# First raw-engine version of the fused DLRM tower: row gathers, per-sample Gram matrices, pair extraction and a three-layer MLP, synchronised by hand over four superblocks

A Trainium2 kernel in raw Bass, reviewed for correctness before it was run.

## The reference

~~~python
import numpy as np
import jax
import jax.numpy as jnp
def _softmax(x, axis=-1):
    return jax.nn.softmax(x, axis=axis)
def _gelu(x):
    return jax.nn.gelu(x, approximate=True)
def _silu(x):
    return jax.nn.silu(x)
def _sigmoid(x):
    return jax.nn.sigmoid(x)
def _layernorm(x, axis=-1, eps=1e-05):
    m = jnp.mean(x, axis=axis, keepdims=True)
    v = jnp.var(x, axis=axis, keepdims=True)
    return (x - m) / jnp.sqrt(v + eps)
def _scatter_add(tgt, idx, src, axis=0):
    return tgt.at[idx].add(src)
def _segment_sum(src, seg, n):
    return jax.ops.segment_sum(src, seg, n)
kernel_name = 'mk_dlrm_tower_d1_rec_r8_f6bb90'
def setup_inputs(seed: int=0):
    np.random.seed(seed)
    _w = jnp.asarray
    def _rec_inputs():
        import jax
        import jax.numpy as jnp
        _tk = jax.random.key(seed)
        ids = jnp.stack([jax.random.randint(jax.random.fold_in(_tk, 200 + f), (2048,), 0, v, jnp.int32) for f, v in enumerate([1000, 12500, 1000, 125000, 1250, 1000, 1000, 12500, 1000, 1000, 1250, 12500, 1000, 12500, 1000, 1250, 1000, 1000, 1250, 1000, 1000, 1000, 12500, 1000, 1250, 1000])], axis=1)
        tbl_0 = 0.05 * jax.random.normal(jax.random.fold_in(_tk, 500 + 0), (1000, 128), jnp.float32)
        tbl_1 = 0.05 * jax.random.normal(jax.random.fold_in(_tk, 500 + 1), (12500, 128), jnp.float32)
        tbl_2 = 0.05 * jax.random.normal(jax.random.fold_in(_tk, 500 + 2), (1000, 128), jnp.float32)
        tbl_3 = 0.05 * jax.random.normal(jax.random.fold_in(_tk, 500 + 3), (125000, 128), jnp.float32)
        tbl_4 = 0.05 * jax.random.normal(jax.random.fold_in(_tk, 500 + 4), (1250, 128), jnp.float32)
        tbl_5 = 0.05 * jax.random.normal(jax.random.fold_in(_tk, 500 + 5), (1000, 128), jnp.float32)
        tbl_6 = 0.05 * jax.random.normal(jax.random.fold_in(_tk, 500 + 6), (1000, 128), jnp.float32)
        tbl_7 = 0.05 * jax.random.normal(jax.random.fold_in(_tk, 500 + 7), (12500, 128), jnp.float32)
        tbl_8 = 0.05 * jax.random.normal(jax.random.fold_in(_tk, 500 + 8), (1000, 128), jnp.float32)
        tbl_9 = 0.05 * jax.random.normal(jax.random.fold_in(_tk, 500 + 9), (1000, 128), jnp.float32)
        tbl_10 = 0.05 * jax.random.normal(jax.random.fold_in(_tk, 500 + 10), (1250, 128), jnp.float32)
        tbl_11 = 0.05 * jax.random.normal(jax.random.fold_in(_tk, 500 + 11), (12500, 128), jnp.float32)
        tbl_12 = 0.05 * jax.random.normal(jax.random.fold_in(_tk, 500 + 12), (1000, 128), jnp.float32)
        tbl_13 = 0.05 * jax.random.normal(jax.random.fold_in(_tk, 500 + 13), (12500, 128), jnp.float32)
        tbl_14 = 0.05 * jax.random.normal(jax.random.fold_in(_tk, 500 + 14), (1000, 128), jnp.float32)
        tbl_15 = 0.05 * jax.random.normal(jax.random.fold_in(_tk, 500 + 15), (1250, 128), jnp.float32)
        tbl_16 = 0.05 * jax.random.normal(jax.random.fold_in(_tk, 500 + 16), (1000, 128), jnp.float32)
        tbl_17 = 0.05 * jax.random.normal(jax.random.fold_in(_tk, 500 + 17), (1000, 128), jnp.float32)
        tbl_18 = 0.05 * jax.random.normal(jax.random.fold_in(_tk, 500 + 18), (1250, 128), jnp.float32)
        tbl_19 = 0.05 * jax.random.normal(jax.random.fold_in(_tk, 500 + 19), (1000, 128), jnp.float32)
        tbl_20 = 0.05 * jax.random.normal(jax.random.fold_in(_tk, 500 + 20), (1000, 128), jnp.float32)
        tbl_21 = 0.05 * jax.random.normal(jax.random.fold_in(_tk, 500 + 21), (1000, 128), jnp.float32)
        tbl_22 = 0.05 * jax.random.normal(jax.random.fold_in(_tk, 500 + 22), (12500, 128), jnp.float32)
        tbl_23 = 0.05 * jax.random.normal(jax.random.fold_in(_tk, 500 + 23), (1000, 128), jnp.float32)
        tbl_24 = 0.05 * jax.random.normal(jax.random.fold_in(_tk, 500 + 24), (1250, 128), jnp.float32)
        tbl_25 = 0.05 * jax.random.normal(jax.random.fold_in(_tk, 500 + 25), (1000, 128), jnp.float32)
        _rk = jax.random.fold_in(_tk, 7)
        r_dense_output = -0.000520686 + 1.00062 * jax.random.normal(jax.random.fold_in(_rk, 101), (2048, 128), jnp.float32)
        W_top1 = 0.0405887 * jax.random.normal(jax.random.fold_in(_tk, 801), (607, 512), jnp.float32)
        W_top2 = 0.0441942 * jax.random.normal(jax.random.fold_in(_tk, 802), (512, 256), jnp.float32)
        W_top3 = 0.0625 * jax.random.normal(jax.random.fold_in(_tk, 803), (256, 1), jnp.float32)
        b_top1 = jnp.zeros((512,), jnp.float32)
        b_top2 = jnp.zeros((256,), jnp.float32)
        return (r_dense_output, ids, tbl_0, tbl_1, tbl_2, tbl_3, tbl_4, tbl_5, tbl_6, tbl_7, tbl_8, tbl_9, tbl_10, tbl_11, tbl_12, tbl_13, tbl_14, tbl_15, tbl_16, tbl_17, tbl_18, tbl_19, tbl_20, tbl_21, tbl_22, tbl_23, tbl_24, tbl_25, W_top1, b_top1, W_top2, b_top2, W_top3)
    r_dense_output, ids, tbl_0, tbl_1, tbl_2, tbl_3, tbl_4, tbl_5, tbl_6, tbl_7, tbl_8, tbl_9, tbl_10, tbl_11, tbl_12, tbl_13, tbl_14, tbl_15, tbl_16, tbl_17, tbl_18, tbl_19, tbl_20, tbl_21, tbl_22, tbl_23, tbl_24, tbl_25, W_top1, b_top1, W_top2, b_top2, W_top3 = _rec_inputs()
    def _L0_rec_setup():
        import jax, jax.numpy as jnp
        import numpy as np
        B, NUM_SPARSE, D = (2048, 26, 128)
        key = jax.random.key(seed)
        k1, k2 = jax.random.split(key)
        dense_output = jax.random.normal(k1, (B, D), dtype=jnp.float32)
        embeddings = jax.random.normal(k2, (B, NUM_SPARSE, D), dtype=jnp.float32)
        return {'dense_output': dense_output, 'embeddings': embeddings}
    _L0_rec_all = _L0_rec_setup()
    _L0_rec_in = {k: v for k, v in _L0_rec_all.items() if k in ()}
    del _L0_rec_all
    return {'r_dense_output': r_dense_output, 'ids': ids, 'tbl_0': tbl_0, 'tbl_1': tbl_1, 'tbl_2': tbl_2, 'tbl_3': tbl_3, 'tbl_4': tbl_4, 'tbl_5': tbl_5, 'tbl_6': tbl_6, 'tbl_7': tbl_7, 'tbl_8': tbl_8, 'tbl_9': tbl_9, 'tbl_10': tbl_10, 'tbl_11': tbl_11, 'tbl_12': tbl_12, 'tbl_13': tbl_13, 'tbl_14': tbl_14, 'tbl_15': tbl_15, 'tbl_16': tbl_16, 'tbl_17': tbl_17, 'tbl_18': tbl_18, 'tbl_19': tbl_19, 'tbl_20': tbl_20, 'tbl_21': tbl_21, 'tbl_22': tbl_22, 'tbl_23': tbl_23, 'tbl_24': tbl_24, 'tbl_25': tbl_25, 'W_top1': W_top1, 'b_top1': b_top1, 'W_top2': W_top2, 'b_top2': b_top2, 'W_top3': W_top3}
def reference(r_dense_output, ids, tbl_0, tbl_1, tbl_2, tbl_3, tbl_4, tbl_5, tbl_6, tbl_7, tbl_8, tbl_9, tbl_10, tbl_11, tbl_12, tbl_13, tbl_14, tbl_15, tbl_16, tbl_17, tbl_18, tbl_19, tbl_20, tbl_21, tbl_22, tbl_23, tbl_24, tbl_25, W_top1, b_top1, W_top2, b_top2, W_top3):
    import jax
    import jax.numpy as jnp
    def _L0_rec_ref(dense_output, embeddings):
        import jax, jax.numpy as jnp
        import numpy as np
        B, NUM_SPARSE, D = (2048, 26, 128)
        combined = jnp.concatenate([dense_output[:, None, :], embeddings], axis=1)
        interactions = jnp.einsum('bfd,bgd->bfg', combined, combined)
        F = combined.shape[1]
        iu, ju = jnp.triu_indices(F, k=1)
        interactions_flat = interactions[:, iu, ju]
        return jnp.concatenate([dense_output, interactions_flat], axis=1)
    e = jnp.stack([tbl_0[ids[:, 0]], tbl_1[ids[:, 1]], tbl_2[ids[:, 2]], tbl_3[ids[:, 3]], tbl_4[ids[:, 4]], tbl_5[ids[:, 5]], tbl_6[ids[:, 6]], tbl_7[ids[:, 7]], tbl_8[ids[:, 8]], tbl_9[ids[:, 9]], tbl_10[ids[:, 10]], tbl_11[ids[:, 11]], tbl_12[ids[:, 12]], tbl_13[ids[:, 13]], tbl_14[ids[:, 14]], tbl_15[ids[:, 15]], tbl_16[ids[:, 16]], tbl_17[ids[:, 17]], tbl_18[ids[:, 18]], tbl_19[ids[:, 19]], tbl_20[ids[:, 20]], tbl_21[ids[:, 21]], tbl_22[ids[:, 22]], tbl_23[ids[:, 23]], tbl_24[ids[:, 24]], tbl_25[ids[:, 25]]], axis=1)
    z = _L0_rec_ref(r_dense_output, e)
    z = z.reshape(z.shape[0], -1)
    h = jnp.concatenate([z, r_dense_output], axis=1)
    h = jnp.maximum(h @ W_top1 + b_top1, 0.0)
    h = jnp.maximum(h @ W_top2 + b_top2, 0.0)
    y = h @ W_top3
    return y
_drawn_inputs = setup_inputs
def setup_inputs(seed=0):
    import zlib
    import numpy as np
    out = dict(_drawn_inputs(seed))
    spreads = {'b_top1': (0.0, 0.1), 'b_top2': (0.0, 0.1)}
    factors = {}
    for name, (base, spread) in spreads.items():
        noise = np.random.default_rng([zlib.crc32(name.encode()), seed]).standard_normal(out[name].shape)
        drawn = base * np.exp(spread * noise) if base else spread * noise
        out[name] = jnp.asarray(drawn.astype(out[name].dtype))
    for name, factor in factors.items():
        out[name] = (out[name] * factor).astype(out[name].dtype)
    return out
~~~

## The kernel

A first version; none has passed the check yet.

The kernel runs the whole tower in fp32 on one core, in four superblocks of 512 samples, each made of four 128-sample tiles. Embedding rows are gathered and transposed on the tensor engine. Each sample's 27x27 Gram matrix is a small matmul placed in one of four 32-partition strips, and the upper triangle is turned back to feature-major for the MLP. The two copies of the dense vector are folded by adding their weight rows. VectorE and ScalarE split the PSUM evacuation by bank, and explicit semaphores order everything.

~~~python
import concourse.bass as bass
from concourse import mybir
from contextlib import ExitStack
def dlrm_tower_kernel(nc, dense, ids, tables, w_top1, b_top1, w_top2, b_top2, w_top3, out):
    fp32 = mybir.dt.float32
    i32 = mybir.dt.int32
    ALU = mybir.AluOpType
    ACT = mybir.ActivationFunctionType
    P = 128
    NT = len(tables)
    F = NT + 1
    D = dense.shape[1]
    B = dense.shape[0]
    J, Q = 4, 32
    TILES = 4
    SB = B // (P * TILES)
    N = P * TILES
    GROUPS = [range(g, min(g + 4, F)) for g in range(0, F, 4)]
    NG = len(GROUPS)
    QB = 16
    NP = F * (F - 1) // 2
    ZC = 3
    ZP = NP // ZC
    OFF = [f * (F - 1) - f * (f - 1) // 2 for f in range(F)]
    VF = [range(f, min(f + 4, F - 1)) for f in range(0, F - 1, 4)]
    H1, H2 = w_top1.shape[1], w_top2.shape[1]
    M1, M2 = H1 // P, H2 // P
    ctx = ExitStack()
    with ctx:
        def sb_(name, shape, dt=fp32):
            return ctx.enter_context(nc.sbuf_tensor(name, shape, dt))
        def sem(name):
            return ctx.enter_context(nc.semaphore(name))
        idx = [sb_(f"idx{s}", [P, NT], i32) for s in range(2)]
        emb = [sb_(f"emb{s}", [P, F, D]) for s in range(2)]
        embT = [sb_(f"embT{s}", [P, P * F + 32 - F]) for s in range(2)]
        denseT = sb_("denseT", [P, J, TILES * Q])
        gram = sb_("gram", [P, F, TILES * Q])
        pairs = sb_("pairs", [P, J, NP])
        pairsT = sb_("pairsT", [ZP, ZC, N])
        h1 = sb_("h1", [P, M1, N])
        h2 = sb_("h2", [P, M2, N])
        y = sb_("y", [1, N])
        w1z = sb_("w1z", [ZP, ZC, H1])
        w1a = sb_("w1a", [P, H1])
        w1b = sb_("w1b", [P, H1])
        w1d = sb_("w1d", [P, H1])
        w2 = sb_("w2", [P, M1, H2])
        w3 = sb_("w3", [P, M2])
        b1 = sb_("b1", [P, M1])
        b2 = sb_("b2", [P, M2])
        ident = sb_("ident", [P, P])
        def banks(name, n):
            return [ctx.enter_context(nc.psum_tensor(f"{name}{i}", [P, 512], fp32)) for i in range(n)]
        tp = banks("tp", 2)
        gp = banks("gp", 2)
        vp = banks("vp", 2)
        mp = banks("mp", 2)
        s_const = sem("s_const")
        s_idc = sem("s_idc")
        s_w = sem("s_w")
        s_w1d = sem("s_w1d")
        s_idx = [sem(f"s_idx{s}") for s in range(2)]
        s_dense = [sem(f"s_dense{s}") for s in range(2)]
        s_emb = [[sem(f"s_emb{s}_{g}") for g in range(NG)] for s in range(2)]
        tp_full = [sem(f"tp_full{b}") for b in range(2)]
        tp_free = [sem(f"tp_free{b}") for b in range(2)]
        gp_full = [sem(f"gp_full{b}") for b in range(2)]
        gp_free = [sem(f"gp_free{b}") for b in range(2)]
        vp_full = [sem(f"vp_full{b}") for b in range(2)]
        vp_free = [sem(f"vp_free{b}") for b in range(2)]
        mp_full = [sem(f"mp_full{b}") for b in range(2)]
        mp_free = [sem(f"mp_free{b}") for b in range(2)]
        s_y = sem("s_y")
        s_out = sem("s_out")
        TP_USES = TILES * NG // 2
        GP_USES = TILES
        VP_BATCHES = len(VF) + ZC
        VP_USES = VP_BATCHES // 2
        MP_USES = [M1 // 2 + M2 // 2 + 1, M1 // 2 + M2 // 2]
        assert TILES * NG % 2 == 0 and VP_BATCHES % 2 == 0 and P * TILES * SB == B
        def wait(eng, semaphore, value):
            if not isinstance(value, int) or value > 0:
                eng.wait_ge(semaphore, value)
        def wait_turned(eng, sb, t, g):
            n = t * NG + g
            wait(eng, tp_full[n % 2], sb * TP_USES + n // 2 + 1)
        block = ctx.enter_context(nc.Block())
        @block.sync
        def _(sp):
            def tile(sb, t):
                s = t % 2
                wait_turned(sp, sb, t - 2, NG - 1)
                row = sb * N + t * P
                sp.dma_start(idx[s][:, :], ids[bass.ds(row, P), :]).then_inc(s_idx[s], 16)
                sp.dma_start(emb[s][:, 0, :], dense[bass.ds(row, P), :]).then_inc(s_dense[s], 16)
            def superblock(sb):
                for t in range(TILES):
                    tile(sb, t)
            sp.dma_start(idx[0][:, :], ids[0:P, :]).then_inc(s_idx[0], 16)
            sp.dma_start(emb[0][:, 0, :], dense[0:P, :]).then_inc(s_dense[0], 16)
            sp.dma_start(idx[1][:, :], ids[P:2 * P, :]).then_inc(s_idx[1], 16)
            sp.dma_start(emb[1][:, 0, :], dense[P:2 * P, :]).then_inc(s_dense[1], 16)
            sp.dma_start(w1a[:, :], w_top1[0:D, :]).then_inc(s_w, 16)
            sp.dma_start(w1b[:, :], w_top1[D + NP:, :]).then_inc(s_w, 16)
            sp.dma_start(w1z[:, :, :], w_top1[D:D + NP, :].rearrange("(c p) n -> p c n", p=ZP)).then_inc(s_w, 16)
            sp.dma_start(w2[:, :, :], w_top2.rearrange("(k p) n -> p k n", p=P)).then_inc(s_w, 16)
            sp.dma_start(w3[:, :], w_top3).then_inc(s_w, 16)
            sp.dma_start(b1[:, :], b_top1).then_inc(s_w, 16)
            sp.dma_start(b2[:, :], b_top2).then_inc(s_w, 16)
            for t in range(2, TILES):
                tile(0, t)
            with sp.Fori(1, SB) as sb:
                superblock(sb)
        W_LOADED = 7 * 16
        @block.gpsimd
        def _(pool):
            nc.gpsimd.memset(ident[:, :], 0.0).then_inc(s_idc, 1)
            for s in range(2):
                nc.gpsimd.memset(embT[s][:, P * F:], 0.0).then_inc(s_const, 1)
            pool.wait_ge(s_idc, 1)
            nc.gpsimd.affine_select(out=ident[:, :], in_=ident[:, :], compare_op=ALU.not_equal, fill=1.0,
                                    base=0, pattern=[[-1, P]], channel_multiplier=1).then_inc(s_const, 1)
            turned = [pool.alloc_register(f"turned{b}") for b in range(2)]
            for b in range(2):
                pool.reg_mov(turned[b], 1)
            def superblock(sb):
                for t in range(TILES):
                    s = t % 2
                    pool.wait_ge(s_idx[s], sb * 32 + (t // 2 + 1) * 16)
                    for g, vectors in enumerate(GROUPS):
                        if not isinstance(sb, int) or t >= 2:
                            b = (t * NG + g) % 2
                            pool.wait_ge(tp_full[b], turned[b])
                            pool.reg_add(turned[b], turned[b], 1)
                        for f in vectors:
                            if f:
                                nc.gpsimd.indirect_dma_start(
                                    emb[s][:, f, :], None, tables[f - 1],
                                    bass.IndirectOffsetOnAxis(ap=idx[s][:, f - 1:f], axis=0),
                                ).then_inc(s_emb[s][g], 16)
            superblock(0)
            with pool.Fori(1, SB) as sb:
                superblock(sb)
        def embT_of(s, g):
            v = GROUPS[g]
            return embT[s][:, 0:P * F].rearrange("p (b f) -> p f b", f=F)[:, v[0]:v[-1] + 1, :]
        def tp_of(b, g):
            return tp[b][:, 0:len(GROUPS[g]) * P].rearrange("p (f b) -> p f b", b=P)
        def evacuate(eng, copy, sb, mine, vmine):
            for t in range(TILES):
                s = t % 2
                for g in range(NG):
                    n = t * NG + g
                    b = n % 2
                    if not mine(n):
                        continue
                    eng.wait_ge(tp_full[b], sb * TP_USES + n // 2 + 1)
                    if g == 0:
                        copy(denseT[:, :, t * Q:(t + 1) * Q],
                             tp[b][:, 0:P].rearrange("p (j q) -> p j q", q=Q))
                    copy(embT_of(s, g), tp_of(b, g)).then_inc(tp_free[b], 1)
                for b in range(2):
                    if vmine == b:
                        eng.wait_ge(gp_full[b], sb * GP_USES + t + 1)
                        at = t * Q + b * QB
                        copy(gram[:, :, :].rearrange("p f r -> p r f")[:, at:at + QB, :],
                             gp[b][:, 0:QB * F].rearrange("p (q f) -> p q f", f=F)).then_inc(gp_free[b], 1)
            for k, vectors in enumerate(VF):
                b = k % 2
                if b != vmine:
                    continue
                eng.wait_ge(vp_full[b], sb * VP_USES + k // 2 + 1)
                for i, f in enumerate(vectors):
                    last = copy(pairs[:, :, OFF[f]:OFF[f] + F - 1 - f],
                                vp[b][:, i * P:(i + 1) * P].rearrange("p (j f) -> p j f", f=32)[:, :, f + 1:F])
                last.then_inc(vp_free[b], 1)
            for c in range(ZC):
                k = len(VF) + c
                b = k % 2
                if b != vmine:
                    continue
                eng.wait_ge(vp_full[b], sb * VP_USES + k // 2 + 1)
                copy(pairsT[:, c, :], vp[b][0:ZP, :]).then_inc(vp_free[b], 1)
        @block.vector
        def _(dve):
            dve.wait_ge(s_w, W_LOADED)
            nc.vector.tensor_tensor(w1d[:, :], w1a[:, :], w1b[:, :], ALU.add).then_inc(s_w1d, 1)
            def superblock(sb):
                evacuate(dve, nc.vector.tensor_copy, sb, lambda n: n % 2 == 0, 0)
                for k in range(M1 + M2):
                    b = k % 2
                    if b == 0:
                        dve.wait_ge(mp_full[b], sb * MP_USES[b] + k // 2 + 1)
                        if k < M1:
                            dst, bias = h1[:, k, :], b1[:, k:k + 1]
                        else:
                            dst, bias = h2[:, k - M1, :], b2[:, k - M1:k - M1 + 1]
                        nc.vector.tensor_scalar(dst, mp[b][:, :], bias, 0.0, ALU.add, ALU.max).then_inc(mp_free[b], 1)
            superblock(0)
            with dve.Fori(1, SB) as sb:
                superblock(sb)
        @block.scalar
        def _(act):
            act.wait_ge(s_w, W_LOADED)
            def copy(dst, src):
                return nc.scalar.activation(dst, src, ACT.Copy)
            def superblock(sb):
                evacuate(act, copy, sb, lambda n: n % 2 == 1, 1)
                for k in range(M1 + M2):
                    b = k % 2
                    if b == 1:
                        act.wait_ge(mp_full[b], sb * MP_USES[b] + k // 2 + 1)
                        if k < M1:
                            dst, bias = h1[:, k, :], b1[:, k:k + 1]
                        else:
                            dst, bias = h2[:, k - M1, :], b2[:, k - M1:k - M1 + 1]
                        nc.scalar.activation(dst, mp[b][:, :], ACT.Relu, bias=bias).then_inc(mp_free[b], 1)
                k = M1 + M2
                act.wait_ge(mp_full[0], sb * MP_USES[0] + k // 2 + 1)
                wait(act, s_out, sb * 16)
                copy(y[:, :], mp[0][0:1, :]).then_inc(mp_free[0], 1)
                act.wait_ge(mp_free[0], sb * MP_USES[0] + k // 2 + 1)
                act.dma_start(out[bass.ds(sb * N, N), :].rearrange("n o -> o n"), y[:, :]).then_inc(s_out, 16)
            superblock(0)
            with act.Fori(1, SB) as sb:
                superblock(sb)
            act.wait_ge(s_out, SB * 16)
        @block.tensor
        def _(pe):
            pe.wait_ge(s_const, 3)
            pe.wait_ge(s_w, W_LOADED)
            pe.wait_ge(s_w1d, 1)
            def superblock(sb):
                for t in range(TILES):
                    s = t % 2
                    for g, vectors in enumerate(GROUPS):
                        n = t * NG + g
                        b = n % 2
                        if g == 0:
                            pe.wait_ge(s_dense[s], sb * 32 + (t // 2 + 1) * 16)
                        rows = 16 * len([f for f in vectors if f])
                        pe.wait_ge(s_emb[s][g], sb * 2 * rows + (t // 2 + 1) * rows)
                        wait(pe, tp_free[b], sb * TP_USES + n // 2)
                        for i, f in enumerate(vectors):
                            last = nc.tensor.transpose(tp[b][:, i * P:(i + 1) * P], emb[s][:, f, :], ident[:, :])
                        last.then_inc(tp_full[b], 1)
                    for b in range(2):
                        pe.wait_ge(tp_free[b], sb * TP_USES + ((t + 1) * NG + 1 - b) // 2)
                    for b in range(2):
                        wait(pe, gp_free[b], sb * GP_USES + t)
                        for j in range(J):
                            for q in range(QB):
                                at = (j * Q + b * QB + q) * F
                                last = nc.tensor.matmul(gp[b][32 * j:32 * j + 32, q * F:(q + 1) * F],
                                                        embT[s][:, at:at + 32], embT[s][:, at:at + F],
                                                        start=True, stop=True)
                        last.then_inc(gp_full[b], 1)
                for b in range(2):
                    pe.wait_ge(gp_free[b], (sb + 1) * GP_USES)
                for k, vectors in enumerate(VF):
                    b = k % 2
                    wait(pe, vp_free[b], sb * VP_USES + k // 2)
                    for i, f in enumerate(vectors):
                        last = nc.tensor.transpose(vp[b][:, i * P:(i + 1) * P], gram[:, f, :], ident[:, :])
                    last.then_inc(vp_full[b], 1)
                for b in range(2):
                    pe.wait_ge(vp_free[b], sb * VP_USES + (len(VF) + 1 - b) // 2)
                for c in range(ZC):
                    k = len(VF) + c
                    b = k % 2
                    pe.wait_ge(vp_free[b], sb * VP_USES + k // 2)
                    for j in range(J):
                        last = nc.tensor.transpose(vp[b][0:ZP, j * P:(j + 1) * P],
                                                   pairs[:, j, c * ZP:(c + 1) * ZP], ident[:, :])
                    last.then_inc(vp_full[b], 1)
                for b in range(2):
                    pe.wait_ge(vp_free[b], (sb + 1) * VP_USES)
                for m in range(M1):
                    b = m % 2
                    wait(pe, mp_free[b], sb * MP_USES[b] + m // 2)
                    cols = slice(m * P, (m + 1) * P)
                    nc.tensor.matmul(mp[b][:, :], w1d[:, cols], denseT[:, :, :].rearrange("p j r -> p (j r)"), start=True, stop=False)
                    for c in range(ZC):
                        last = nc.tensor.matmul(mp[b][:, :], w1z[:, c, cols], pairsT[:, c, :],
                                                start=False, stop=(c == ZC - 1))
                    last.then_inc(mp_full[b], 1)
                for b in range(2):
                    pe.wait_ge(mp_free[b], sb * MP_USES[b] + M1 // 2)
                for m in range(M2):
                    b = m % 2
                    for k in range(M1):
                        last = nc.tensor.matmul(mp[b][:, :], w2[:, k, m * P:(m + 1) * P], h1[:, k, :],
                                                start=(k == 0), stop=(k == M1 - 1))
                    last.then_inc(mp_full[b], 1)
                for b in range(2):
                    pe.wait_ge(mp_free[b], sb * MP_USES[b] + (M1 + M2) // 2)
                for k in range(M2):
                    last = nc.tensor.matmul(mp[0][0:1, :], w3[:, k:k + 1], h2[:, k, :],
                                            start=(k == 0), stop=(k == M2 - 1))
                last.then_inc(mp_full[0], 1)
            superblock(0)
            with pe.Fori(1, SB) as sb:
                superblock(sb)
TILE, TILES, QUADS = 128, 4, 4
def in_tiles(a):
    q = TILE // QUADS
    a = a.reshape(a.shape[0] // (TILE * TILES), QUADS, TILES, q, a.shape[1])
    return a.transpose(0, 2, 1, 3, 4).reshape(-1, a.shape[4])
def kernel(**inputs):
    import numpy as np
    import concourse.bacc as bacc
    from concourse.bass_utils import run_bass_kernel_spmd
    nc = bacc.Bacc("TRN2", target_bir_lowering=False, num_devices=1)
    arrays = {}
    def feed(name, a):
        a = np.ascontiguousarray(a)
        arrays[f"in_{name}"] = a
        return nc.dram_tensor(f"in_{name}", a.shape, mybir.dt.from_np(a.dtype), kind="ExternalInput").ap()
    dense = feed("dense", in_tiles(np.asarray(inputs["r_dense_output"])))
    ids = feed("ids", in_tiles(np.asarray(inputs["ids"])))
    tables = [feed(f"tbl_{i}", np.asarray(inputs[f"tbl_{i}"])) for i in range(26)]
    by_partition = {n: np.asarray(inputs[n]).reshape(-1, TILE).T for n in ("b_top1", "b_top2", "W_top3")}
    rest = [feed(n, by_partition.get(n, np.asarray(inputs[n]))) for n in ("W_top1", "b_top1", "W_top2", "b_top2", "W_top3")]
    out = nc.dram_tensor("out_y", (dense.shape[0], 1), mybir.dt.float32, kind="ExternalOutput").ap()
    dlrm_tower_kernel(nc, dense, ids, tables, *rest, out)
    r = run_bass_kernel_spmd(nc, [arrays], core_ids=[0])
    return r.results[0]["out_y"]
~~~

## The check

The check is the build for the chip, then a run in the instruction-level simulator with its race detector on. The run must end, and the outputs must be finite and agree with the reference within bounds. The ways it can end:

A. it passes
B. a data race: two accesses to the same memory (SBUF, PSUM or DRAM) that nothing orders, a PSUM bank conflict among them
C. a semaphore race: a wait that different increments can meet, or an increment or clear that is not ordered with a wait and can change what the wait sees
D. deadlock or hang: instructions wait on each other for ever, whether the build finds the cycle, the simulator stops, or the run times out
E. NaN or inf turns up in an output or on the way
F. wrong values: finite, but they differ from the reference by more than the check allows
G. a read of memory that was never written or still holds another tile's data, or an access out of bounds
H. the build refuses the kernel: no space, an operand or instruction that the hardware rules do not allow, or a check of the builder such as low-precision accumulation
I. the chip stops the program with an error

## The review, before the run

Constants: F=27, NG=7, SB=4, N=512, TP_USES=14, GP_USES=4, VP_USES=5, MP_USES=[4,3], ZP=117.

**Gather buffers `emb`, `idx`.** SP reloads both after `wait_turned(sp, sb, t - 2, NG - 1)`. For sb=1, t=0, n=-8, so it waits for `tp_full[0]` >= 11. That is group n=20 of superblock 0, the last group of tile 2. For t=1, n=-1 gives `tp_full[1]` >= 14, which is n=27. Both are right. PE passes those groups only after `s_emb`, so the gathers have finished with `idx`.

Pool gates each regather with `pool.wait_ge(tp_full[b], turned[b])`. The register starts at 1 and steps once per use. Tile t-2 lies 14 groups back, so the parity matches and use k waits for transpose batch k. If the wait were evaluated after `reg_add`, it would only ask for one later batch, which already has its data. That is still safe and cannot hang.

**DMA semaphores.** `s_emb` rises by 48 (groups 0 and 6) or 64 per tile, and PE waits for the full multiple. The next increments are gated by that group's own transpose. `s_idx` and `s_dense` have one transfer in flight per slot. `s_w` is waited on only at its total, 112.

**`tp` banks and `embT`.** PE waits for `sb * TP_USES + n // 2` frees. Before the Gram it waits for the ceiling or floor of 7(t+1)/2 per bank, so all of `embT` is present. Rewriting `embT[s]` two tiles later needs a `tp_full` that PE raises after the earlier Gram. The Trainium skill's "TensorE: Matmul & The Clock Gate" says matmuls start and end in program order, so that increment covers the reads. The `denseT` copy precedes the copy that raises `tp_free` on the same engine.

**Gram.** The last stationary slice ends at 127*27+32 = 3461, exactly the `embT` width. Its five padding columns are zeroed and covered by `pe.wait_ge(s_const, 3)`. Rows 27 to 31 of each strip are finite cross terms, dropped by `[:, :, f + 1:F]`. Each bank holds 16*27=432 columns. Repeated `start=True` in a bank clears only the accumulate bits and not the data, per the skill's "PSUM — Partial Sum Buffer". No group is left open.

**`vp`.** Seven batches plus three give five uses per bank. The barrier before the back-transposes is 4 and 3, and k=7, 8, 9 wait for 3, 4, 4. `OFF[25]+1` = 351, so `pairs` is fully written.

**`mp`.** Bank 0 frees are three from VectorE and one from ScalarE. PE's wait for three precedes the final matmul, so the fourth can only be ScalarE's. `y` is guarded by `s_out` before overwrite and by `mp_free[0]` before the store.

**Layout.** `in_tiles` places original row j*128+t*32+q at t*128+j*32+q. `denseT` and `pairsT` both flatten back to j*128+t*32+q, so `out` is in original order. `w1z` rows c*117+p match the pair order. Biases and `w3` are transposed on the host to match.

**Space and numerics.** SBUF use is about 115 KiB per partition. The eight PSUM tensors fill the eight banks exactly. All arithmetic is fp32.

**Least trust.** First is the Gram output `gp[b][32 * j:32 * j + 32, ...]` at j=3. It starts at partition 96 with no explicit tile position, so it depends on the builder inferring one. The skill's TensorE page lists 96 among the legal start positions. Second is the raw register given to `wait_ge`: a stale cached value of 1 would let gathers overwrite `emb` early.

Third, VectorE and ScalarE write `embT` and `gram` concurrently in interleaved strides. The bytes are disjoint, but a detector using bounding ranges would object.

No count, wait or index came out wrong.

A 58%, B 11%, C 4%, D 5%, E 1%, F 5%, G 2%, H 13%, I 1%.

Forecast: A

## The result

The version passed the check.

## Why

The pass agrees with the counts. No earlier try and no run with a part left out is shown, so each slip below is reasoned from the code and not run.

**Reloading `idx` and `emb`.** SP reloads a slot after `wait_turned(sp, sb, t - 2, NG - 1)`. In superblock 0, t=2 gives n=6, so SP waits for `tp_full[0]` >= 4. At sb=1, t=0 gives n=-8 and a wait for 11, which is group n=20 of superblock 0. PE transposes that last group only after every gather of the older tile has been waited for through `s_emb`, so `idx[s]` is no longer being read. Waiting for group 0 instead could leave later gathers still reading `idx[s]`.

**Gathers.** Pool's `turned[b]` starts at 1 and steps once per use. From tile 2 of superblock 0 on, a gather for group n waits for the transpose of n-14, in the same bank and slot. It takes 7 steps per bank in superblock 0 and 14 in each of three more, so it last waits for 49 of 56 increments.

**`embT` before the Gram.** PE waits for `((t + 1) * NG + 1 - b) // 2` frees per bank. At t=0 that is 4 and 3. Using 3 for both would let the Gram run before group 6 was copied.

**Gram strips.** The stationary slice is 32 wide, `embT[s][:, at:at + 32]`, so all 32 partitions of each strip are written although only 27 rows matter. The last slice ends at 3429+32 = 3461, the tensor's width, and the five extra columns are zeroed and covered by `pe.wait_ge(s_const, 3)`. A slice F wide would leave five rows per strip unwritten for the evacuating copy to read. Rows 27 to 31 are dropped later by `[:, :, f + 1:F]`.

**Reuse across superblocks.** `denseT`, `gram`, `pairs`, `pairsT`, `h1` and `h2` have one copy each. A rewrite always follows a `tp_full`, `gp_full`, `vp_full` or `mp_full` of the next superblock, which PE raises after its last read in the current one. Each region also keeps the same writing engine, because the batch numbers n and k restart in every superblock, so their parity repeats, and `gram` is split by the bank number b.

**`mp` counts.** Bank 0 has four uses per superblock and bank 1 three, as `MP_USES` says. If bank 0 also had 3, VectorE at sb=1 would wait for `mp_full[0]` >= 4, which the final matmul of superblock 0 already met. It would then read the bank too early.

**Output row `y`.** Bank 0's fourth free comes from ScalarE, after PE has waited for VectorE's three. Therefore `act.wait_ge(mp_free[0], sb * MP_USES[0] + k // 2 + 1)` does mean that `y` is written before its store. `wait(act, s_out, sb * 16)` protects the previous store.

**Values.** `in_tiles` puts original row j*128+t*32+q at t*128+j*32+q within a superblock. `denseT` and `pairsT` flatten to j*128+t*32+q, so both agree on the column and the result is in original order. Without the host shuffle the outputs would be permuted. Folding `w1a` and `w1b` is valid because both multiply the same dense vector, and PE waits for `s_w1d`.

**Not settled.** The pass shows that output strips starting at partition 96, register-valued waits and interleaved strided writes were accepted here. It does not show how the builder or the detector handles them in general, nor how much error margin remained.

## On a chip

No chip run is shown, so accuracy of the fp32 matmuls on silicon and behaviour under real DMA timing remain open. The PSUM banks depend wholly on the semaphores: the Trainium skill's "PSUM — Partial Sum Buffer" says the hardware neither arbitrates nor stalls a collision: it raises an error notification, and colliding accesses can give wrong data. By that same page the accumulate bits left by an earlier kernel should do no harm, because the code opens each matmul accumulation group with `start=True`; the `transpose` calls pass no such flag, so for them this rests on the builder.

## The review in hindsight

The forecast was right. The deciding step was working the wait values out with numbers, above all n=-8 and n=-1 at the superblock boundary, the `embT` width of 3461, and the split of bank 0's four frees between VectorE and ScalarE. Its three doubtful places all came out harmless in this run, and it kept them as doubts instead of turning them into a fault.

Two flaws are real. The review worked out reuse across trips for `embT`, `y` and the gather buffers, but not for `denseT`, `gram`, `pairs`, `pairsT`, `h1` and `h2`, which also have a single copy across four superblocks. They are safe for the same reason, since PE raises the next `*_full` only after its earlier reads, but the review did not say so.

The SBUF total was also slightly off. The allocations add up to 114,440 bytes per partition, about 112 KiB and not 115 KiB, which changes nothing against the space available.

## What to carry to other kernels

When hand-written semaphores count over a loop, work out the wait values at the first trip, the second trip and any negative index, and match each to a named increment. Give every bank its own uses per trip, because a bank with one extra use makes a shared constant wrong from the second trip on. For each single-copy buffer, find the semaphore that the reader raises after its last read and the next writer waits for. Where a matmul fills only part of a strip that is later copied whole, check that the padding rows are written with finite data.
